# A change to a kernel

A Trainium2 kernel in Tile. Each change is traced through the code before it is run; then its result is given, and at the end why.

## The inputs

The reference program's inputs, by name, type and shape:

~~~text
x: float32 [1, 256, 512]
ctx_1024: float32 [1, 25088, 512]
L0_xattn_Wq: float32 [128, 512]
L0_xattn_bq: float32 [128]
L0_xattn_Wk: float32 [128, 512]
L0_xattn_bk: float32 [128]
L0_xattn_Wv: float32 [512, 512]
L0_xattn_bv: float32 [512]
L0_attn_W_kv_down: float32 [512, 128]
L0_attn_W_k_up: float32 [128, 512]
L0_attn_W_v_up: float32 [128, 512]
L0_attn_W_q: float32 [512, 512]
L0_attn_W_q_rope: float32 [512, 32]
L0_attn_W_k_rope: float32 [128, 32]
L0_attn_W_o: float32 [512, 512]
L0_ffn_gate_w: float32 [8, 512]
L0_ffn_wg: float32 [8, 512, 128]
L0_ffn_wu: float32 [8, 512, 128]
L0_ffn_wd: float32 [8, 128, 512]
~~~

## The kernel

This version passes the check below.

~~~python
import math
from contextlib import ExitStack
import concourse.bass as bass
import concourse.tile as tile
from concourse import mybir
from concourse._compat import with_exitstack
F32 = mybir.dt.float32
FPR = mybir.dt.float32r
BF16 = mybir.dt.bfloat16
AF = mybir.ActivationFunctionType
ALU = mybir.AluOpType
PSUM = bass.MemoryType.PSUM
P = 128
EPS = 1e-5
NEG = -1e30
SPIN = 9
@with_exitstack
def perceiver_block_kernel(
    es: ExitStack,
    tc: tile.TileContext,
    x: bass.AP,
    ctx: bass.AP,
    ctxT: bass.AP,
    wqT: bass.AP,
    wkT: bass.AP,
    wvT: bass.AP,
    bq: bass.AP,
    bk: bass.AP,
    bv: bass.AP,
    wkq: bass.AP,
    wkup: bass.AP,
    wvup: bass.AP,
    wqa: bass.AP,
    wkr: bass.AP,
    wo: bass.AP,
    gate: bass.AP,
    wg: bass.AP,
    wu: bass.AP,
    wd: bass.AP,
    consts: bass.AP,
    out: bass.AP,
):
    nc = tc.nc
    NG = ctxT.shape[0]
    cp = es.enter_context(tc.tile_pool(name="cp", bufs=1))
    w8 = es.enter_context(tc.tile_pool(name="w8", bufs=6))
    b2 = es.enter_context(tc.tile_pool(name="b2", bufs=2, space=PSUM))
    b1 = es.enter_context(tc.tile_pool(name="b1", bufs=2, space=PSUM))
    cc = es.enter_context(tc.tile_pool(name="cc", bufs=2, space=PSUM))
    def psum2():
        return b2.tile([P, 1024], F32, tag="b2", name="b2t")
    def psum1():
        return b1.tile([P, 512], F32, tag="b1", name="b1t")
    def psumc():
        return cc.tile([P, 512], F32, tag="cc", name="cct")
    def mm3(ps, pairs, first=True, last=True):
        n = 3 * len(pairs)
        i = 0
        for sh, sl, mh, ml in pairs:
            for w, m in ((sh, mh), (sl, mh), (sh, ml)):
                nc.tensor.matmul(ps, lhsT=w, rhs=m, start=first and i == 0, stop=last and i == n - 1)
                i += 1
    def mm_hi(ps, pairs):
        for i, (sh, sl, mh, ml) in enumerate(pairs):
            nc.tensor.matmul(ps, lhsT=sh, rhs=mh, start=i == 0, stop=False)
            nc.tensor.matmul(ps, lhsT=sh, rhs=ml, start=False, stop=False)
    def mm_lo(ps, pairs):
        for i, (sh, sl, mh, ml) in enumerate(pairs):
            nc.tensor.matmul(ps, lhsT=sl, rhs=mh, start=False, stop=i == len(pairs) - 1)
    main = ExitStack()
    mp = main.enter_context(tc.tile_pool(name="mp", bufs=1))
    raw = main.enter_context(tc.tile_pool(name="raw", bufs=2))
    spl = main.enter_context(tc.tile_pool(name="spl", bufs=3))
    zp = main.enter_context(tc.tile_pool(name="zp", bufs=2))
    xs = cp.tile([P, 2, 512], F32, name="xs")
    con = cp.tile([P, 768], F32, name="con")
    wk = mp.tile([P, 4, 128], F32, name="wk")
    wq = mp.tile([P, 4, 128], F32, name="wq")
    bqt = cp.tile([P, 1], F32, name="bqt")
    bkt = cp.tile([P, 1], F32, name="bkt")
    bvb = cp.tile([P, 512], F32, name="bvb")
    gw = cp.tile([P, 4, 8], F32, name="gw")
    ctxv = ctx.rearrange("(g p j) d -> g p j d", p=P, j=4)
    RT, RN, ST, SN, KP, K, Z = {}, {}, {}, {}, {}, {}, {}
    def load_t(g, part=None):
        if g < NG:
            if g not in RT:
                RT[g] = raw.tile([P, 4, 512], F32, tag="xT", name="xT")
            c = slice(0, 4) if part is None else slice(part, part + 1)
            nc.sync.dma_start(RT[g][:, c, :], ctxT[g][:, c, :])
    def load_n(g, parts=1):
        if 0 <= g < NG:
            b = raw.tile([P, 4, 512], F32, tag="xN", name="xN")
            for i in range(0, 4, 4 // parts):
                c = slice(i, i + 4 // parts)
                nc.sync.dma_start(b[:, c, :], ctxv[g][:, c, :])
            RN[g] = b
    xv = x.rearrange("(t p) d -> p t d", p=P)
    nc.sync.dma_start(wk[:, 0, :], wkT[:, 0, :])
    load_t(0, 0)
    nc.sync.dma_start(wk[:, 1:4, :], wkT[:, 1:4, :])
    nc.sync.dma_start(xs[:, 0, :], xv[:, 0, :])
    nc.sync.dma_start(xs[:, 1, :], xv[:, 1, :])
    for c in range(1, 4):
        load_t(0, c)
    nc.sync.dma_start(con[:, 0:P], consts[:, 0:P])
    nc.sync.dma_start(wq, wqT)
    nc.sync.dma_start(bkt, bk.rearrange("(p o) -> p o", o=1))
    nc.sync.dma_start(bqt, bq.rearrange("(p o) -> p o", o=1))
    for c in range(4):
        load_t(1, c)
    load_n(0, 2)
    load_t(2)
    load_n(1)
    load_t(3)
    ident = con[:, 0:128]
    tabq = con[:, 128:384]
    tabk = con[:, 384:640]
    cmask = con[:, 640:768]
    mh = cp.tile([P, 1], F32, name="mh")
    nc.gpsimd.memset(mh, -0.5)
    ones = cp.tile([P, 1], F32, name="ones")
    nc.gpsimd.memset(ones, 1.0)
    warm = cp.tile([P, 1], F32, name="warm")
    nc.scalar.activation(warm, ones, AF.Sigmoid)
    idle = mp.tile([P, 512], BF16, tag="stage", name="idle", bufs=2)
    nc.vector.memset(idle, 0.0)
    spin = psum2()
    for _ in range(SPIN):
        nc.tensor.matmul(spin[:, 0:512], lhsT=idle[:, 0:P], rhs=idle, start=True, stop=True)
    zacc = mp.tile([P, 4, 256], F32, name="zacc")
    nc.gpsimd.memset(zacc, 0.0)
    def row_stats(t):
        s6 = cp.tile([P, 6], F32, name="s6", bufs=2)
        mv = cp.tile([P, 2], F32, name="mv", bufs=2)
        rs = cp.tile([P, 1], F32, name="rs", bufs=2)
        nc.vector.bn_stats(s6, xs[:, t, :])
        nc.vector.bn_aggr(mv, s6)
        nc.vector.tensor_scalar_add(rs, mv[:, 1:2], EPS)
        nc.gpsimd.tensor_tensor(rs, rs, mh, ALU.pow)
        return mv, rs
    def normalize(dst, t, mv, rs):
        nc.vector.tensor_scalar(dst, xs[:, t, :], mv[:, 0:1], rs, ALU.subtract, ALU.mult)
    def layer_norm(dst, t):
        normalize(dst, t, *row_stats(t))
    def transposed(src, bank=psum1):
        ps = bank()
        for c in range(4):
            nc.tensor.transpose(ps[:, c * P : (c + 1) * P], src[:, c * P : (c + 1) * P], ident)
        return ps.rearrange("p (c q) -> p c q", c=4)
    def split(h, l, a):
        nc.scalar.copy(h, a)
        nc.vector.tensor_tensor(l, a, h.bitcast(F32), ALU.subtract)
    def half_tiles(nm):
        return [[spl.tile([P, 2, 512], FPR, tag=n + nm, name=n + nm) for n in "hl"] for _ in range(2)]
    def split_t(g, part=None):
        if g < NG:
            a = RT[g]
            if g not in ST:
                ST[g] = half_tiles("T")
            if part is None:
                for i, (h, l) in enumerate(ST[g]):
                    split(h, l, a[:, 2 * i : 2 * i + 2, :])
            else:
                h, l = ST[g][part // 2]
                split(h[:, part % 2, :], l[:, part % 2, :], a[:, part, :])
    def split_n(g, part=None):
        if 0 <= g < NG:
            b = RN[g]
            if g not in SN:
                SN[g] = half_tiles("N")
            for i in range(2) if part is None else (part,):
                h, l = SN[g][i]
                split(h, l, b[:, 2 * i : 2 * i + 2, :])
    def keys_product(g, cs):
        if g not in KP:
            KP[g] = psum1()
        mm3(KP[g], [(wkh[:, c, :], wkl[:, c, :], *(m[:, c % 2, :] for m in ST[g][c // 2])) for c in cs],
            first=cs[0] == 0, last=cs[-1] == 3)
    def keys_out(g):
        ps = KP.pop(g)
        kh = zp.tile([P, 512], FPR, name="kh")
        kl = zp.tile([P, 512], FPR, name="kl")
        nc.scalar.activation(kh, ps, AF.Identity, bias=bkt)
        nc.vector.scalar_tensor_tensor(kl, ps, bkt, kh.bitcast(F32), ALU.add, ALU.subtract)
        K[g] = (kh, kl)
    def keys(g):
        if g < NG:
            keys_product(g, range(4))
            keys_out(g)
    zscale = 1.0 / math.sqrt(128.0)
    def scores_product(g):
        kh, kl = K.pop(g)
        ps = psum2().rearrange("p (j q) -> p j q", j=4)
        for j in range(4):
            s = slice(j * P, (j + 1) * P)
            mm3(ps[:, j, :], [(kh[:, s], kl[:, s], qh, ql)])
        return ps
    def scores_out(g, ps, parts=1):
        zh = zp.tile([P, 4, 256], FPR, name="zh")
        z = zp.tile([P, 4, 256], F32, tag="z", name="z", bufs=1)
        zl = zp.tile([P, 4, 256], FPR, name="zl")
        for i in range(0, 4, 4 // parts):
            c = slice(i, i + 4 // parts)
            nc.scalar.activation(zh[:, c], ps[:, c], AF.Sigmoid, scale=zscale)
            nc.scalar.activation(z[:, c], ps[:, c], AF.Sigmoid, scale=zscale)
            nc.vector.tensor_tensor(zl[:, c], z[:, c], zh.bitcast(F32)[:, c], ALU.subtract)
        nc.gpsimd.tensor_tensor(zacc, zacc, z, ALU.add)
        if g == NG - 1:
            nc.scalar.activation(warm, z[:, 0, 0:1], AF.Exp)
        Z[g] = (zh, zl)
    def scores(g):
        if 0 <= g < NG:
            scores_out(g, scores_product(g))
    def mix(g, qs=(0, 1), js=range(4)):
        zh, zl = Z[g]
        for j in js:
            h, l = (m[:, j % 2, :] for m in SN[g][j // 2])
            for q in qs:
                s = slice(q * P, (q + 1) * P)
                mm3(ups[q], [(zh[:, j, s], zl[:, j, s], h, l)],
                    first=g == 0 and j == 0, last=g == NG - 1 and j == 3)
    def weight(pool, shape, src, name, tag=None):
        h = pool.tile(shape, FPR, tag=tag or name + "h", name=name + "h")
        l = pool.tile(shape, FPR, tag=tag or name + "l", name=name + "l")
        cut = shape[1] if len(shape) == 2 else 1024 // shape[2]
        def step(s):
            f = src[:, s]
            a = mp.tile([P, 1024], F32, tag="stage", name="stage", bufs=2)
            n = math.prod(f.shape[1:])
            a = a[:, :n]
            if len(shape) == 3:
                a = a.rearrange("p (c n) -> p c n", n=shape[2])
            nc.sync.dma_start(a, f)
            nc.gpsimd.tensor_copy(h[:, s], a)
            nc.gpsimd.tensor_tensor(l[:, s], a, h.bitcast(F32)[:, s], ALU.subtract)
        return h, l, [lambda i=i: step(slice(i, min(shape[1], i + cut))) for i in range(0, shape[1], cut)]
    wv_h, wv_l, st_wv = weight(w8, [P, 4, 512], wvT, "wv", "w8")
    wqa_h, wqa_l, st_wqa = weight(w8, [P, 4, 512], wqa, "wqa", "w8")
    wo_h, wo_l, st_wo = weight(w8, [P, 4, 512], wo, "wo", "w8")
    wkq_h, wkq_l, st_wkq = weight(cp, [P, 4, 256], wkq, "wkq")
    kup_h, kup_l, st_kup = weight(cp, [P, 512], wkup, "kup")
    vup_h, vup_l, st_vup = weight(cp, [P, 512], wvup, "vup")
    wkr_h, wkr_l, st_wkr = weight(cp, [P, 128], wkr, "wkr")
    side = []
    for st in (st_wv, st_wkq, st_kup, st_vup, st_wkr, st_wqa, st_wo):
        side += st
    side.append(lambda: nc.sync.dma_start(bvb, bv.partition_broadcast(P)))
    side.append(lambda: nc.sync.dma_start(gw, gate))
    side.append(lambda: nc.sync.dma_start(con[:, P:], consts[:, P:]))
    ordered = ExitStack()
    ordered.enter_context(tc.manual_schedule())
    wkh = mp.tile([P, 4, 128], FPR, name="wkh")
    wkl = mp.tile([P, 4, 128], FPR, name="wkl")
    xn = zp.tile([P, 2, 512], F32, tag="z", name="xn", bufs=1)
    xnT = zp.tile([P, 4, 256], F32, tag="zh", name="xnT")
    split(wkh[:, 0, :], wkl[:, 0, :], wk[:, 0, :])
    split_t(0, 0)
    keys_product(0, (0,))
    split(wkh[:, 1:4, :], wkl[:, 1:4, :], wk[:, 1:4, :])
    st = [row_stats(t) for t in range(2)]
    split_t(0, 1)
    keys_product(0, (1,))
    for t in range(2):
        normalize(xn[:, t, :], t, *st[t])
    pt = [transposed(xn[:, t, :], psumc) for t in range(2)]
    split_t(0, 2)
    split_t(0, 3)
    for t in range(2):
        nc.scalar.copy(xnT[:, :, t * P : (t + 1) * P], pt[t])
    keys_product(0, (2, 3))
    qps = psumc()[:, :256]
    for c in range(4):
        nc.tensor.matmul(qps, lhsT=wq[:, c, :], rhs=xnT[:, c, :], start=c == 0, stop=c == 3)
    split_t(1, 0)
    keys_out(0)
    split_t(1, 1)
    qh = mp.tile([P, 256], FPR, name="qh")
    ql = mp.tile([P, 256], FPR, name="ql")
    nc.scalar.activation(qh, qps, AF.Identity, bias=bqt)
    nc.vector.scalar_tensor_tensor(ql, qps, bqt, qh.bitcast(F32), ALU.add, ALU.subtract)
    keys_product(1, (0, 1))
    split_t(1, 2)
    split_t(1, 3)
    ps = scores_product(0)
    split_n(0, 0)
    scores_out(0, ps, 2)
    keys_product(1, (2, 3))
    keys_out(1)
    split_n(0, 1)
    ups = [psumc() for _ in range(2)]
    split_t(2)
    mix(0)
    for i in range(2, NG + 1):
        if i > 2:
            load_t(i + 1)
        load_n(i)
        split_t(i + 1)
        keys(i)
        scores(i - 1)
        split_n(i - 1)
        if 2 < i < NG:
            mix(i - 2)
        if i >= 6:
            for _ in range(-(-len(side) // max(1, NG - 2 - i))):
                if side:
                    side.pop(0)()
    assert not side
    us = zp.tile([P, 2, 512], F32, tag="z", name="us", bufs=1)
    uh = mp.tile([P, 4, 256], FPR, tag="stage", name="uh", bufs=2)
    ul = mp.tile([P, 4, 256], FPR, tag="stage", name="ul", bufs=2)
    def rows(t):
        return slice(t * P, (t + 1) * P)
    def hi_lo(h, l, ps):
        nc.scalar.copy(h, ps)
        nc.vector.tensor_tensor(l, ps, h.bitcast(F32), ALU.subtract)
    def product(t, lhs_h, lhs_l, w_h, w_l, cs, ps):
        mm3(ps, [(lhs_h[:, c, rows(t)], lhs_l[:, c, rows(t)], w_h[:, c, :], w_l[:, c, :]) for c in cs],
            first=cs[0] == 0, last=cs[-1] == 3)
    def add_rows(t, ps):
        nc.vector.tensor_tensor(xs[:, t, :], ps, xs[:, t, :], ALU.add)
    mix(NG - 2, (0,))
    mix(NG - 2, (1,), (0, 1))
    mix(NG - 1, (0,))
    zrow = zp.tile([P, 256], F32, tag="kh", name="zrow")
    nc.vector.reduce_sum(zrow, zacc.rearrange("p j q -> p q j"), axis=mybir.AxisListType.X)
    nc.scalar.copy(us[:, 0, :], ups[0])
    mix(NG - 2, (1,), (2, 3))
    hi_lo(uh[:, :, rows(0)], ul[:, :, rows(0)], transposed(us[:, 0, :]))
    zps = psum2()
    zsum = cp.tile([P, 2], F32, name="zsum")
    for t in range(2):
        nc.tensor.matmul(zps[:, t : t + 1], lhsT=zrow[:, rows(t)], rhs=ones, start=True, stop=True)
    nc.vector.tensor_copy(zsum, zps[:, 0:2])
    for t in range(2):
        nc.vector.scalar_tensor_tensor(xs[:, t, :], bvb, zsum[:, t : t + 1], xs[:, t, :], ALU.mult, ALU.add)
    mix(NG - 1, (1,))
    nc.scalar.copy(us[:, 1, :], ups[1])
    x1 = [psumc() for _ in range(2)]
    product(0, uh, ul, wv_h, wv_l, (0, 1), x1[0])
    ut = transposed(us[:, 1, :])
    product(0, uh, ul, wv_h, wv_l, (2, 3), x1[0])
    hi_lo(uh[:, :, rows(1)], ul[:, :, rows(1)], ut)
    product(1, uh, ul, wv_h, wv_l, range(4), x1[1])
    add_rows(0, x1[0])
    main.close()
    fp = es.enter_context(tc.tile_pool(name="fp", bufs=1))
    wg_h = fp.tile([P, 4, 1024], FPR, name="wgh")
    wg_l = fp.tile([P, 4, 1024], FPR, name="wgl")
    wu_f = [w8.tile([P, 2, 1024], F32, tag="w8", name=f"wuf{k}") for k in range(2)]
    nxh = [fp.tile([P, 4, P], FPR, name=f"nxh{t}") for t in range(2)]
    nxl = [fp.tile([P, 4, P], FPR, name=f"nxl{t}") for t in range(2)]
    at = ExitStack()
    ap = at.enter_context(tc.tile_pool(name="ap", bufs=1))
    aq = at.enter_context(tc.tile_pool(name="aq", bufs=2))
    kd = [[ap.tile([P, 4, 256], FPR, name=f"kd{n}{c}") for c in range(4)] for n in "hl"]
    zero = ap.tile([P, 1, 1], F32, name="zero")
    nc.vector.memset(zero, 0.0)
    def clear(n, c, eng):
        eng(kd[n][c], zero.to_broadcast([P, 4, 256]))
    stage = []
    def wg_load(c):
        a = aq.tile([P, 1024], F32, tag="e", name="wgs")
        nc.sync.dma_start(a, wg[:, c, :])
        stage.append(a)
    def wg_hi(c):
        nc.scalar.copy(wg_h[:, c, :], stage[c])
    def wg_lo(c):
        for i in range(2):
            s = slice(i * 512, (i + 1) * 512)
            nc.gpsimd.tensor_tensor(wg_l[:, c, s], stage[c][:, s], wg_h.bitcast(F32)[:, c, s], ALU.subtract)
    wg_load(0)
    wg_load(1)
    nat = [ap.tile([P, 768], F32, tag=f"nat{t}", name=f"nat{t}") for t in range(2)]
    qth = ap.tile([P, 4, 256], FPR, name="qth")
    qtl = ap.tile([P, 4, 256], FPR, name="qtl")
    cqh = ap.tile([P, 2, 256], FPR, name="cqh")
    cql = ap.tile([P, 2, 256], FPR, name="cql")
    v = ap.tile([P, 2, 512], F32, name="v")
    xn = [aq.tile([P, 512], F32, tag="xn", name="xn") for _ in range(2)]
    xh = [aq.tile([P, 4, P], FPR, tag="xh", name="xh") for _ in range(2)]
    xl = [aq.tile([P, 4, P], FPR, tag="xl", name="xl") for _ in range(2)]
    ckh, ckl = cqh[:, 0, :], cql[:, 0, :]
    qrh, qrl = cqh[:, 1, :], cql[:, 1, :]
    def terms(t, w_h, w_l):
        return [(xh[t][:, c, :], xl[t][:, c, :], w_h[:, c, :], w_l[:, c, :]) for c in range(4)]
    def natural(t, ps):
        nc.scalar.copy(nat[t][:, 512:640], ps[:, 512:640])
        nc.vector.tensor_tensor(nat[t][:, 640:768], ps[:, 640:768], tabq[:, rows(t)], ALU.mult)
        nc.scalar.copy(nat[t][:, 0:512], ps[:, 0:512])
    def turn_ck(t):
        ps = psum1()[:, :256]
        for c in range(2):
            nc.tensor.transpose(ps[:, rows(c)], nat[t][:, 512 + c * P : 512 + (c + 1) * P], ident)
        return ps.rearrange("p (c q) -> p c q", c=2)
    def values(t):
        ps = psumc()
        mm3(ps, [(ckh[:, rows(t)], ckl[:, rows(t)], vup_h, vup_l)])
        return ps
    s0 = row_stats(0)
    for c in range(2):
        clear(0, c, nc.scalar.copy)
        clear(1, c, nc.scalar.copy)
    normalize(xn[0], 0, *s0)
    pt0 = transposed(xn[0])
    nc.scalar.copy(xh[0], pt0)
    add_rows(1, x1[1])
    s1 = row_stats(1)
    nc.vector.tensor_tensor(xl[0], pt0, xh[0].bitcast(F32), ALU.subtract)
    wg_hi(0)
    wg_hi(1)
    pq0 = psum2()
    tk, tq = terms(0, wkq_h, wkq_l), terms(0, wqa_h, wqa_l)
    mm_hi(pq0[:, 512:768], tk)
    mm_hi(pq0[:, 0:512], tq)
    normalize(xn[1], 1, *s1)
    wg_lo(0)
    wg_lo(1)
    wg_load(2)
    wg_load(3)
    pt1 = transposed(xn[1])
    mm_lo(pq0[:, 512:768], tk)
    mm_lo(pq0[:, 0:512], tq)
    hi_lo(xh[1], xl[1], pt1)
    natural(0, pq0)
    clear(0, 2, nc.vector.tensor_copy)
    pq1 = psum2()
    tk, tq = terms(1, wkq_h, wkq_l), terms(1, wqa_h, wqa_l)
    mm_hi(pq1[:, 512:768], tk)
    mm_hi(pq1[:, 0:512], tq)
    tc0 = turn_ck(0)
    tq0 = transposed(nat[0])
    mm_lo(pq1[:, 512:768], tk)
    mm_lo(pq1[:, 0:512], tq)
    hi_lo(cqh[:, :, rows(0)], cql[:, :, rows(0)], tc0)
    hi_lo(qth[:, :, rows(0)], qtl[:, :, rows(0)], tq0)
    natural(1, pq1)
    v0 = values(0)
    tc1 = turn_ck(1)
    tq1 = transposed(nat[1])
    hi_lo(cqh[:, :, rows(1)], cql[:, :, rows(1)], tc1)
    pr = psumc()[:, :256]
    mm3(pr, [(wkr_h, wkr_l, ckh, ckl)])
    krf = aq.tile([P, 256], F32, tag="rb", name="krf")
    krh = ap.tile([P, 256], FPR, name="krh")
    krl = ap.tile([P, 256], FPR, name="krl")
    nc.vector.tensor_tensor(krf, pr, tabk, ALU.mult)
    nc.scalar.copy(krh, krf)
    nc.vector.tensor_tensor(krl, krf, krh.bitcast(F32), ALU.subtract)
    pk = psum2().rearrange("p (c k) -> p c k", c=4)
    def k_chunk(c):
        s = slice(c * P, (c + 1) * P)
        mm3(pk[:, c, :], [(kup_h[:, s], kup_l[:, s], ckh, ckl)])
    def k_blocks(c):
        kh, kl = kd[0][c], kd[1][c]
        parts = [slice(32 * j, 32 * (j + 1)) for j in range(4)]
        for j, r in enumerate(parts):
            nc.scalar.copy(kh[r, j, :], pk[r, c, :])
        for j, r in enumerate(parts):
            nc.vector.tensor_tensor(kl[r, j, :], pk[r, c, :], kh.bitcast(F32)[r, j, :], ALU.subtract)
    k_chunk(0)
    k_chunk(1)
    k_blocks(0)
    rm = ap.tile([P, 2, 256], F32, name="rm")
    ps = psum1()
    for t in range(2):
        mm3(ps[:, t * 256 : (t + 1) * 256], [(qrh[:, rows(t)], qrl[:, rows(t)], krh, krl)])
    nc.vector.tensor_tensor(rm[:, 0, 0:P], ps[:, 0:P], cmask, ALU.add)
    nc.vector.tensor_tensor(rm[:, 1, P : 2 * P], ps[:, 256 + P : 512], cmask, ALU.add)
    nc.vector.tensor_copy(rm[:, 1, 0:P], ps[:, 256 : 256 + P])
    k_chunk(2)
    k_chunk(3)
    k_blocks(1)
    hi_lo(qth[:, :, rows(1)], qtl[:, :, rows(1)], tq1)
    nc.scalar.copy(v[:, 0, :], v0)
    clear(1, 2, nc.scalar.copy)
    clear(0, 3, nc.vector.tensor_copy)
    clear(1, 3, nc.scalar.copy)
    k_blocks(2)
    k_blocks(3)
    v1 = values(1)
    nc.scalar.copy(v[:, 1, :], v1)
    wg_hi(2)
    wg_hi(3)
    wg_lo(2)
    wg_lo(3)
    for k in range(2):
        nc.sync.dma_start(wu_f[k], wu[:, 2 * k : 2 * k + 2, :])
    ath = ap.tile([P, 4, 256], FPR, tag="nat0", name="ath")
    atl = ap.tile([P, 4, 256], FPR, tag="nat1", name="atl")
    class Unit:
        def __init__(self, c, t):
            self.c, self.t, self.w = c, t, (t + 1) * P
        def scores(self):
            c, t, w = self.c, self.t, self.w
            ps = psum2()
            pv = ps[:, : 4 * w].rearrange("p (h k) -> p h k", h=4)
            kh, kl = kd[0][c], kd[1][c]
            for b in range(t + 1):
                hs = slice(0, 4) if t == 0 else slice(2 * b, 2 * b + 2)
                mm3(pv[:, hs, :], [(qth[:, c, rows(t)], qtl[:, c, rows(t)], kh[:, hs, :w], kl[:, hs, :w])])
            self.e = aq.tile([P, 4, 256], F32, tag="e", name="e")
            self.nb = aq.tile([P, 4], F32, name="nb", bufs=3)
            for h in range(4):
                nc.vector.tensor_tensor_reduce(self.e[:, h, :w], pv[:, h, :], rm[:, t, :w], -0.125, 3e38,
                                               ALU.add, ALU.min, self.nb[:, h : h + 1])
        def exp(self):
            e, w = self.e, self.w
            self.sums = aq.tile([P, 4], F32, name="sums", bufs=3)
            for h in range(4):
                nc.scalar.activation(e[:, h, :w], e[:, h, :w], AF.Exp, bias=self.nb[:, h : h + 1], scale=-1.0,
                                     accum_out=self.sums[:, h : h + 1])
        def invert(self):
            self.ri = aq.tile([P, 128], F32, name="ri")
            nc.vector.reciprocal(self.sums, self.sums)
            nc.gpsimd.tensor_copy(self.ri.rearrange("p (h d) -> p h d", h=4),
                                  self.sums.unsqueeze(2).to_broadcast([P, 4, 32]))
        def turn(self):
            self.pt = aq.tile([P, 2, 4, 128], F32, name="pt")
            for b in range(self.t + 1):
                ps = psum1()
                for h in range(4):
                    nc.tensor.transpose(ps[:, h * P : (h + 1) * P], self.e[:, h, b * P : (b + 1) * P], ident)
                eng = nc.vector.tensor_copy if b == 0 else nc.scalar.copy
                eng(self.pt[:, b], ps.rearrange("p (h q) -> p h q", h=4))
        def mixed(self):
            c, t = self.c, self.t
            ps = psumc()
            for b in range(t + 1):
                for h in range(4):
                    r = slice(32 * h, 32 * (h + 1))
                    n = slice((4 * c + h) * 32, (4 * c + h + 1) * 32)
                    nc.tensor.matmul(ps[r, 0:P], lhsT=v[:, b, n], rhs=self.pt[:, b, h, :], start=b == 0, stop=b == t)
            nc.tensor.matmul(ps[:, P : 2 * P], lhsT=self.ri, rhs=ident, start=True, stop=True)
            rb = aq.tile([P, P], F32, tag="rb", name="rb")
            at = aq.tile([P, P], F32, name="at")
            nc.scalar.copy(rb, ps[:, P : 2 * P])
            nc.vector.tensor_tensor(at, ps[:, 0:P], rb, ALU.mult)
            nc.scalar.copy(ath[:, c, rows(t)], at)
            nc.vector.tensor_tensor(atl[:, c, rows(t)], at, ath.bitcast(F32)[:, c, rows(t)], ALU.subtract)
    def normed(t):
        xn = aq.tile([P, 512], F32, tag="xn", name="fxn")
        layer_norm(xn, t)
        hi_lo(nxh[t], nxl[t], transposed(xn))
    units = [Unit(c, t) for c, t in ((0, 0), (1, 0), (0, 1), (2, 0), (1, 1), (3, 0), (2, 1), (3, 1))]
    n = len(units)
    units[0].scores()
    for i in range(n + 2):
        if 1 <= i <= n:
            units[i - 1].turn()
        if i + 1 < n:
            units[i + 1].scores()
        if i < n:
            units[i].exp()
        if 1 <= i <= n:
            units[i - 1].invert()
        if i >= 2:
            u = units[i - 2]
            u.mixed()
            if (u.c, u.t) == (3, 0):
                x2 = psumc()
                product(0, ath, atl, wo_h, wo_l, range(4), x2)
                add_rows(0, x2)
                normed(0)
    x2 = psumc()
    product(1, ath, atl, wo_h, wo_l, range(4), x2)
    add_rows(1, x2)
    normed(1)
    at.close()
    ff = es.enter_context(tc.tile_pool(name="ff", bufs=1))
    fq = es.enter_context(tc.tile_pool(name="fq", bufs=2))
    wu_h = ff.tile([P, 4, 1024], FPR, name="wuh")
    wu_l = ff.tile([P, 4, 1024], FPR, name="wul")
    wd_h = [w8.tile([P, 4, 512], FPR, tag="w8", name=f"wd{i}h") for i in range(2)]
    wd_l = [w8.tile([P, 4, 512], FPR, tag="w8", name=f"wd{i}l") for i in range(2)]
    def split_w(h, l, a, eng):
        nc.scalar.copy(h, a)
        eng.tensor_tensor(l, a, h.bitcast(F32), ALU.subtract)
    hot = [ff.tile([P, 8], F32, name=f"hot{t}") for t in range(2)]
    rank = ff.tile([P, 8], F32, name="rank")
    nc.gpsimd.iota(rank, pattern=[[-1, 8]], base=8, channel_multiplier=0, allow_small_or_imprecise_dtypes=True)
    def route(t):
        ps = psumc()
        n = 0
        for c in range(4):
            for a in (nxh[t], nxl[t]):
                nc.tensor.matmul(ps[:, 0:8], lhsT=a.bitcast(F32)[:, c, :], rhs=gw[:, c, :], start=n == 0, stop=n == 7)
                n += 1
        top = fq.tile([P, 1], F32, name="top")
        cand = fq.tile([P, 8], F32, name="cand")
        best = fq.tile([P, 1], F32, name="best")
        nc.vector.reduce_max(top, ps[:, 0:8], axis=mybir.AxisListType.X)
        nc.vector.scalar_tensor_tensor(cand, ps[:, 0:8], top, rank, ALU.is_ge, ALU.mult)
        nc.vector.reduce_max(best, cand, axis=mybir.AxisListType.X)
        nc.vector.tensor_scalar(hot[t], rank, best, None, ALU.is_equal)
    def expand(t, i, ps, k):
        wh, wl = ((wg_h, wg_l), (wu_h, wu_l))[k]
        s = slice(i * 512, (i + 1) * 512)
        mm3(ps[:, k * 512 : (k + 1) * 512], [(nxh[t][:, c, :], nxl[t][:, c, :], wh[:, c, s], wl[:, c, s]) for c in range(4)])
    def inter(t, i, ps):
        r = fq.tile([P, 512], F32, name="r")
        f = fq.tile([P, 512], F32, name="f")
        for e in range(4):
            b = slice(e * P, (e + 1) * P)
            nc.scalar.activation(r[:, b], ps[:, b], AF.Relu, scale=hot[t][:, 4 * i + e : 4 * i + e + 1])
        nc.vector.tensor_tensor(f, ps[:, 512:1024], r, ALU.mult)
        nc.vector.tensor_tensor(f, f, r, ALU.mult)
        return f
    ith = [[fq.tile([P, 4, P], FPR, name=f"ith{i}") for i in range(2)] for t in range(2)]
    itl = [[fq.tile([P, 4, P], FPR, name=f"itl{i}") for i in range(2)] for t in range(2)]
    def turn(t, i, f):
        hi_lo(ith[t][i], itl[t][i], transposed(f))
    def down(t, i):
        mm3(ys[t], [(ith[t][i][:, e, :], itl[t][i][:, e, :], wd_h[i][:, e, :], wd_l[i][:, e, :]) for e in range(4)],
            first=i == 0, last=i == 1)
    def finish(t):
        o = fq.tile([P, 512], F32, name="o")
        nc.vector.tensor_tensor(o, ys[t], xs[:, t, :], ALU.add)
        nc.sync.dma_start(out[rows(t), :], o)
    wds = []
    for k in range(2):
        a = fq.tile([P, 2, 512], F32, name="wds")
        nc.sync.dma_start(a, wd[:, 2 * k : 2 * k + 2, :])
        wds.append(a)
    def wd_split(k):
        s = slice(2 * (k % 2), 2 * (k % 2) + 2)
        split_w(wd_h[k // 2][:, s, :], wd_l[k // 2][:, s, :], wds[k], nc.gpsimd)
        if k < 2:
            a = fq.tile([P, 2, 512], F32, name="wds")
            nc.sync.dma_start(a, wd[:, 2 * k + 4 : 2 * k + 6, :])
            wds.append(a)
    for c in range(4):
        split_w(wu_h[:, c, :], wu_l[:, c, :], wu_f[c // 2][:, c % 2, :], (nc.vector, nc.gpsimd)[c % 2])
    p00, p01 = psum2(), psum2()
    expand(0, 0, p00, 0)
    route(0)
    expand(0, 1, p01, 0)
    expand(0, 0, p00, 1)
    route(1)
    f00 = inter(0, 0, p00)
    expand(0, 1, p01, 1)
    for k in range(2):
        wd_split(k)
    f01 = inter(0, 1, p01)
    ys = [psumc() for _ in range(2)]
    p10 = psum2()
    expand(1, 0, p10, 0)
    turn(0, 0, f00)
    expand(1, 0, p10, 1)
    turn(0, 1, f01)
    for k in range(2, 4):
        wd_split(k)
    f10 = inter(1, 0, p10)
    p11 = psum2()
    expand(1, 1, p11, 0)
    expand(1, 1, p11, 1)
    turn(1, 0, f10)
    down(0, 0)
    f11 = inter(1, 1, p11)
    down(0, 1)
    finish(0)
    down(1, 0)
    turn(1, 1, f11)
    down(1, 1)
    finish(1)
    ordered.close()
def layout(inputs):
    import numpy as np
    def arr(n):
        return np.asarray(inputs[n])
    def cols(a):
        d, n = a.shape
        return a.reshape(d // P, P, n).transpose(1, 0, 2)
    x = arr("x")
    ctx = arr("ctx_1024")
    T, D = x.shape[1:]
    S = ctx.shape[1]
    half = 16
    swap = np.r_[half : 2 * half, 0:half]
    wqr = arr("L0_attn_W_q_rope")
    wkr = arr("L0_attn_W_k_rope")
    wg = arr("L0_ffn_wg")
    wu = arr("L0_ffn_wu")
    E = wg.shape[0]
    inv = np.float32(1.0) / np.float32(10000.0) ** (np.arange(0, 32, 2, dtype=np.float32) / np.float32(32))
    fr = np.outer(np.arange(T, dtype=np.float32), inv)
    cos, sin = np.cos(fr).T, np.sin(fr).T
    c = np.concatenate([cos, cos])
    s = np.concatenate([-sin, sin])
    consts = np.zeros((P, 768), np.float32)
    consts[:, 0:128] = np.eye(P)
    consts[:, 128:384] = np.concatenate([c, s, c, s]).T.reshape(2, P, P).transpose(1, 0, 2).reshape(P, 256)
    consts[:, 384:640] = np.concatenate([c, s, s, c])
    consts[:, 640:768] = np.triu(np.full((P, P), NEG, np.float32), 1)
    d = {
        "x": x[0],
        "ctx": ctx[0],
        "ctxT": ctx[0].reshape(S // 512, P, 4, D // P, P).transpose(0, 4, 3, 2, 1).reshape(S // 512, P, D // P, 512),
        "wqT": cols(arr("L0_xattn_Wq").T),
        "wkT": cols(arr("L0_xattn_Wk").T),
        "wvT": cols(arr("L0_xattn_Wv").T),
        "bq": arr("L0_xattn_bq"),
        "bk": arr("L0_xattn_bk"),
        "bv": arr("L0_xattn_bv"),
        "wkq": cols(np.concatenate([arr("L0_attn_W_kv_down"), wqr, wqr[:, swap], wqr, wqr[:, swap]], axis=1)),
        "wkup": arr("L0_attn_W_k_up"),
        "wvup": arr("L0_attn_W_v_up"),
        "wqa": cols(arr("L0_attn_W_q")),
        "wkr": np.concatenate([wkr, wkr[:, swap], wkr[:, swap], wkr], axis=1),
        "wo": cols(arr("L0_attn_W_o")),
        "gate": cols(arr("L0_ffn_gate_w").T),
        "wg": cols(wg.transpose(1, 0, 2).reshape(D, E * P)),
        "wu": cols(wu.transpose(1, 0, 2).reshape(D, E * P)),
        "wd": arr("L0_ffn_wd").transpose(1, 0, 2),
        "consts": consts,
    }
    return {k: np.ascontiguousarray(a) for k, a in d.items()}
def kernel(**inputs):
    import numpy as _np
    import concourse.bacc as _bacc
    from concourse.bass_utils import run_bass_kernel_spmd as _run
    nc = _bacc.Bacc("TRN2", target_bir_lowering=False, num_devices=1)
    data = layout(inputs)
    arrays, args = {}, []
    for name, a in data.items():
        arrays[f"in_{name}_dram"] = a
        args.append(nc.dram_tensor(f"in_{name}_dram", a.shape, mybir.dt.from_np(a.dtype), kind="ExternalInput").ap())
    shape = inputs["x"].shape
    args.append(nc.dram_tensor("out_0_dram", tuple(shape[1:]), F32, kind="ExternalOutput").ap())
    with tile.TileContext(nc, schedule_with_timeline_sim=True) as tc:
        perceiver_block_kernel(tc, *args)
    r = _run(nc, [arrays], core_ids=[0])
    return _np.asarray(r.results[0]["out_0_dram"]).reshape(shape)
~~~

## The check

Each version is built for the chip and then run in the instruction-level simulator with its race detector on. The run must end, and the outputs must be finite and agree with the reference within bounds. A version can fail by a data race, a semaphore race, a deadlock, NaN or inf, wrong values, a read of memory that it has not written, or a refusal by the build. The simulator fills memory that was never written with NaN and refuses most reads of bytes that still belong to an earlier tile. Tile gives a tile its slot at its first write; tiles of one tag take their slots in the order in which the code first writes them, while other ready work may be reordered; a deadlock over slots is found when the kernel is built. The race detector takes semaphore waits and drains, with what follows from them, as order. Queue order serves between TensorE's matmuls and transposes, except in the row-tile case below; on another engine it does not order a compute instruction's write after an earlier compute instruction's read, whatever the distance. It also counts as data races, when nothing orders them, two engines on one PSUM bank and 32-partition quadrant, reads included; two matmuls from different row tiles of one tiling mode into one bank and quadrant; and two Pool instructions in which different Q7 cores both read or both write the same 16 partitions, the cores being counted from each operand's start partition. A wait on an engine's compute instruction covers its earlier compute instructions. Most reads of SBUF or PSUM bytes last written under another tensor's name are refused, padding included.

## Change 1, to the kernel above

~~~diff
--- before.py
+++ after.py
@@ -119,6 +119,8 @@
     cmask = con[:, 640:768]
     mh = cp.tile([P, 1], F32, name="mh")
     nc.gpsimd.memset(mh, -0.5)
+    zero = cp.tile([P, 1, 1], F32, name="zero")
+    nc.gpsimd.memset(zero, 0.0)
     ones = cp.tile([P, 1], F32, name="ones")
     nc.gpsimd.memset(ones, 1.0)
     warm = cp.tile([P, 1], F32, name="warm")
@@ -342,7 +344,6 @@
     product(0, uh, ul, wv_h, wv_l, (2, 3), x1[0])
     hi_lo(uh[:, :, rows(1)], ul[:, :, rows(1)], ut)
     product(1, uh, ul, wv_h, wv_l, range(4), x1[1])
-    add_rows(0, x1[0])
     main.close()
     fp = es.enter_context(tc.tile_pool(name="fp", bufs=1))
     wg_h = fp.tile([P, 4, 1024], FPR, name="wgh")
@@ -354,8 +355,6 @@
     ap = at.enter_context(tc.tile_pool(name="ap", bufs=1))
     aq = at.enter_context(tc.tile_pool(name="aq", bufs=2))
     kd = [[ap.tile([P, 4, 256], FPR, name=f"kd{n}{c}") for c in range(4)] for n in "hl"]
-    zero = ap.tile([P, 1, 1], F32, name="zero")
-    nc.vector.memset(zero, 0.0)
     def clear(n, c, eng):
         eng(kd[n][c], zero.to_broadcast([P, 4, 256]))
     stage = []
@@ -397,10 +396,11 @@
         ps = psumc()
         mm3(ps, [(ckh[:, rows(t)], ckl[:, rows(t)], vup_h, vup_l)])
         return ps
-    s0 = row_stats(0)
     for c in range(2):
         clear(0, c, nc.scalar.copy)
         clear(1, c, nc.scalar.copy)
+    add_rows(0, x1[0])
+    s0 = row_stats(0)
     normalize(xn[0], 0, *s0)
     pt0 = transposed(xn[0])
     nc.scalar.copy(xh[0], pt0)
@@ -423,7 +423,8 @@
     mm_lo(pq0[:, 0:512], tq)
     hi_lo(xh[1], xl[1], pt1)
     natural(0, pq0)
-    clear(0, 2, nc.vector.tensor_copy)
+    wg_hi(2)
+    wg_lo(2)
     pq1 = psum2()
     tk, tq = terms(1, wkq_h, wkq_l), terms(1, wqa_h, wqa_l)
     mm_hi(pq1[:, 512:768], tk)
@@ -434,6 +435,8 @@
     mm_lo(pq1[:, 0:512], tq)
     hi_lo(cqh[:, :, rows(0)], cql[:, :, rows(0)], tc0)
     hi_lo(qth[:, :, rows(0)], qtl[:, :, rows(0)], tq0)
+    wg_hi(3)
+    wg_lo(3)
     natural(1, pq1)
     v0 = values(0)
     tc1 = turn_ck(1)
@@ -458,8 +461,8 @@
             nc.scalar.copy(kh[r, j, :], pk[r, c, :])
         for j, r in enumerate(parts):
             nc.vector.tensor_tensor(kl[r, j, :], pk[r, c, :], kh.bitcast(F32)[r, j, :], ALU.subtract)
-    k_chunk(0)
-    k_chunk(1)
+    for c in range(4):
+        k_chunk(c)
     k_blocks(0)
     rm = ap.tile([P, 2, 256], F32, name="rm")
     ps = psum1()
@@ -468,22 +471,9 @@
     nc.vector.tensor_tensor(rm[:, 0, 0:P], ps[:, 0:P], cmask, ALU.add)
     nc.vector.tensor_tensor(rm[:, 1, P : 2 * P], ps[:, 256 + P : 512], cmask, ALU.add)
     nc.vector.tensor_copy(rm[:, 1, 0:P], ps[:, 256 : 256 + P])
-    k_chunk(2)
-    k_chunk(3)
     k_blocks(1)
-    hi_lo(qth[:, :, rows(1)], qtl[:, :, rows(1)], tq1)
     nc.scalar.copy(v[:, 0, :], v0)
-    clear(1, 2, nc.scalar.copy)
-    clear(0, 3, nc.vector.tensor_copy)
-    clear(1, 3, nc.scalar.copy)
-    k_blocks(2)
-    k_blocks(3)
     v1 = values(1)
-    nc.scalar.copy(v[:, 1, :], v1)
-    wg_hi(2)
-    wg_hi(3)
-    wg_lo(2)
-    wg_lo(3)
     for k in range(2):
         nc.sync.dma_start(wu_f[k], wu[:, 2 * k : 2 * k + 2, :])
     ath = ap.tile([P, 4, 256], FPR, tag="nat0", name="ath")
@@ -545,7 +535,11 @@
     units = [Unit(c, t) for c, t in ((0, 0), (1, 0), (0, 1), (2, 0), (1, 1), (3, 0), (2, 1), (3, 1))]
     n = len(units)
     units[0].scores()
+    hi_lo(qth[:, :, rows(1)], qtl[:, :, rows(1)], tq1)
+    nc.scalar.copy(v[:, 1, :], v1)
     for i in range(n + 2):
+        if i in (0, 1):
+            k_blocks(i + 2)
         if 1 <= i <= n:
             units[i - 1].turn()
         if i + 1 < n:
~~~

### Trace

1. The hunks in the diff's order.
 - Setup: `zero` becomes a `cp` tile `[P, 1, 1]`, cleared by `nc.gpsimd.memset`. The later `ap` tile and its VectorE memset go.
 - `add_rows(0, x1[0])` moves from before `main.close()` to after the `clear` loop, with `s0 = row_stats(0)` behind it. It touches `xs[:, 0, :]` and a `cc` slot.
 - `clear(0, 2, nc.vector.tensor_copy)` is replaced by `wg_hi(2)`, `wg_lo(2)` (tag `e`, `wg_h`, `wg_l`).
 - `wg_hi(3)`, `wg_lo(3)` come after the `qth` row-0 split.
 - All four `k_chunk(c)` are issued together, before `k_blocks(0)`.
 - Removed from the middle: `hi_lo(qth rows 1)`, `clear(1, 2)`, `clear(0, 3)`, `clear(1, 3)`, `k_blocks(2)`, `k_blocks(3)`, the `v[:, 1, :]` copy, `wg_hi/wg_lo` of 2 and 3.
 - After `units[0].scores()`: the `qth` row-1 split and the `v[:, 1, :]` copy. In the unit loop, `k_blocks(i + 2)` at i = 0 and 1.

2. `zero`. Its only writer is `nc.gpsimd.memset(zero, 0.0)`, under the name that `clear` reads. The readers are `eng(kd[n][c], zero.to_broadcast([P, 4, 256]))` with ScalarE copies. The tile is in SBUF, which GpSimd may write, and `cp` outlives `main`. Tile makes the cross-engine wait. Growth is one padded tile in `cp` against one less in `ap`. Closed by the memset line.

3. Does the later `add_rows(0, x1[0])` lose its PSUM or feed a stale `xs`? `x1` holds both `cc` slots. The next `psumc()` that is written is in `values(0)`, after `add_rows(0, ...)` and `add_rows(1, x1[1])`. `row_stats(0)` and `normalize(xn[0], 0, *s0)` follow the add. `x1` belongs to `cc`, not to `main`, so `main.close()` does not end it. Closed.

4. Stage tiles. `wg_load(2)` and `wg_load(3)` need the slots of `wgs` 0 and 1, whose last readers `wg_lo(0)` and `wg_lo(1)` come before them. `wg_hi(2)` now follows both loads and `natural(0, pq0)`. It waits for a DMA that itself waits only on earlier work, so no cycle forms. `wg_lo(3)` finishes with stage 3 before `units[0].scores()` writes the first `e`. Outside `wg_lo`, `wg_h[:, 2]`, `wg_l[:, 2]` and the chunk-3 slices are first read in `expand`. Closed.

5. PSUM tag `b1`. `tc1` and `tq1` take two slots; `tc1` is released by the `cqh` split, and `ps = psum1()` for `rm` takes that slot. `tq1` now stays until after `units[0].scores()`. The next `psum1()` is in `turn` at i = 1, after that split. Unit 0 is (0, 0) and reads only `qth[:, 0, rows(0)]`; unit 2 is (0, 1), the first to read row 1, and is scored at i = 1. Closed.

6. PSUM tag `cc`. `v0` and `pr` hold the slots; `pr` is freed by the `krf` multiply and `v0` by `nc.scalar.copy(v[:, 0, :], v0)`, both before `values(1)`. `v1` is copied before the loop, and the next `psumc()` is in `mixed` at i = 2. Closed.

7. PSUM tag `b2`, two slots of two banks each. `pq0` is freed by `natural(0, pq0)`, `pq1` by `natural(1, pq1)`. `pk` takes one slot and now lives until `k_blocks(3)` at i = 1. `units[0].scores()` takes the other. At i = 0, `units[1].scores()` is written while `pk` is still live. Does it wait for ever? Unit 0's four `tensor_tensor_reduce` calls come earlier and free unit 0's slot, so a slot is free if Tile hands out any free slot of the tag. The scheduler allocates from a pool of free slots, so unit 1 takes unit 0's slot. At i = 1, `k_blocks(3)` is the last read of `pk`, ahead of `units[2].scores()`. Only a strict rotation would make this a cycle, and the allocation described is not that. Closed on that ground, with a small remainder of doubt.

8. The four chunks of `pk`. Chunks 0 and 1 fill one bank, chunks 2 and 3 the second (256 fp32 each). Each `k_chunk` is a closed group, `start` on its first matmul. Does chunk 1's start harm chunk 0? By the Trainium skill's PSUM page a start clears bits over the bank, not data, and chunk 0's group has already ended, so its data stand. All writes use full-height operands. ScalarE and VectorE reads of the bank come later and Tile orders them by bank. Closed.

9. The removed clears. `kd` is allocated as `for c in range(4)] for n in "hl"`: eight tiles `[P, 4, 256]`. The surviving clears are `for c in range(2):` with `clear(0, c, ...)` and `clear(1, c, ...)`, so four tiles: c = 0 and c = 1, high and low. The removed lines are exactly (0,2), (1,2), (0,3), (1,3), and no added line calls `clear`. Who writes the rest of the c = 2 and c = 3 tiles?
 - `k_blocks(2)` at i = 0 writes `kh[r, j, :]` and `kl[r, j, :]` for `r = 32j..32j+31`: partitions 0–31 of j = 0, 32–63 of j = 1, 64–95 of j = 2, 96–127 of j = 3.
 - In each head's 256 columns the other 96 partitions have no writer. For example, `kd[0][2][32:128, 0, :]` is never written.

10. Is that part read? Units are (0,0), (1,0), (0,1), (2,0), and so on. Units 0, 1 and 2 use c = 0 and 1, which are cleared. At i = 2, `units[3].scores()` has c = 2, t = 0, w = 128, `hs = slice(0, 4)`. Its moving operand is `kh[:, hs, :w]`, over all 128 partitions, and likewise `kl[:, hs, :w]`. A contraction over 128 rows reads every partition, so the 96 unwritten rows per head are read by the first matmul. The zeros of `clear` were what made the product block diagonal. The read is unconditional.

11. What lies in those bytes? `fp` opens after `main.close()`, then `ap`. `main` held, per partition, about 22 KiB in `mp`, 32 KiB in `raw`, 48 KiB in `spl` and 28 KiB in `zp`, some 130 KiB. `fp` takes 16 + 16 + 8 = 40 KiB, so if the new pools reuse main's space from its start, the 32 KiB of `kd` lie near 40–72 KiB, over bytes written as `xT`, `xN` or split tiles. Those are bytes last written under another tensor's name, so the read is refused. Any bytes not previously written would be unwritten memory instead. Both are reads of memory that the tile has not written, before a NaN can reach an output.

12. Later places. Unit 5 (3, 0), unit 6 (2, 1) and unit 7 (3, 1) repeat the same fault with c = 2 and 3. `v[:, 1]`, `rm` and `ri` have writers before their first reads.

13. Weighing. The slot question of step 7 is only a possibility and is answered by the free-pool allocation. The unwritten rows of steps 9 to 11 are met on every schedule, first at unit 3's first matmul. The forecast is a refused read of `kd` tiles for c = 2.

Verdict before the run: it reads memory that it has not written, or goes out of bounds (chance of passing: 3 in 100).

### Result

The version read memory that it had not written, or went out of bounds.

~~~text
RuntimeError: Attempt to read data for sbuf tensor kdh2_4291 (id: 806) accessed memory that's potentially conflicting with
  - xN_3987 (line 93, id: 760)
~~~

## Trying a fix

Steps 9 to 11 found this fault. `kdh2_4291` (id 806) is `kd[0][2]`, which no surviving `clear` writes, and `xN_3987` (line 93, id 760) is the earlier owner of its bytes. The repair must zero chunks 2 and 3, high and low, before `k_blocks`.

~~~diff
--- before.py
+++ after.py
@@ -397,5 +397,5 @@
         mm3(ps, [(ckh[:, rows(t)], ckl[:, rows(t)], vup_h, vup_l)])
         return ps
-    for c in range(2):
+    for c in range(4):
         clear(0, c, nc.scalar.copy)
         clear(1, c, nc.scalar.copy)
~~~

All eight `kd` tiles are now zeroed whole before any `k_blocks` fills its diagonal parts, so no row of the moving operands lacks a writer. The patch allocates nothing, and its four extra ScalarE copies wait only on `zero` and on earlier users of main's bytes. The failing version got through the build, so a slot deadlock is unlikely. A race or wrong value in the moved `k_blocks`, hidden by the stopped run, is the remaining risk. Chance of passing: 91 in 100.

The patched version passed the check.

The run confirms that, with all eight `kd` tiles zeroed, the check passes and no race or wrong value shows behind the first fault; the patched version was not run on a chip. The patch cures the fault. It gives up some spread: four more ScalarE copies stand ahead of `xh[0]`'s copy, two of them formerly on VectorE. Clears just before `k_blocks(i + 2)` are another place by the code.

## Why change 1 failed

The rule comes from the check's statement: most reads of bytes last written under another tensor's name are refused. Before the change, the removed clears of chunks 2 and 3 protected these lines, as they wrote those `kd` tiles whole; their zeros also made the product block diagonal. That `units[3].scores()` is the reader is likely. By the code a chip would be harmed too: leftover values would be multiplied by the other heads' query rows and added to the scores (not run).

The trace in hindsight. The forecast was right. Steps 9 to 11 decided it, and they hold. Step 7 closed on free-pool slot allocation with a stated remainder of doubt; the build came through to the simulator and the patched version passed, so no slot cycle exists there. The placement in step 11 was conditional on the new pools reusing main's space, and the message bears out that reuse.

To carry over. When a change moves or removes zero-fills of tiles that are later written only in blocks, count the fills against the tiles and check that, in each block's columns, every partition the full-height matmul reads still has a writer.
